# A change to a kernel

A Trainium2 kernel in raw Bass for eight cores. Each change is traced through the code before it is run; then its result is given, and at the end why.

## The inputs

The reference program's inputs, by name, type and shape, before any split over the cores:

~~~text
L0_attn_hidden_states: float32 [1, 2048, 128]
L0_attn_Wq: float32 [128, 128]
L0_attn_bq: float32 [128]
L0_attn_Wk: float32 [128, 128]
L0_attn_bk: float32 [128]
L0_attn_Wv: float32 [128, 128]
L0_attn_bv: float32 [128]
L0_attn_Wo: float32 [128, 128]
L0_attn_bo: float32 [128]
L0_attn_rel_W: float32 [3, 256]
L0_attn_rel_b: float32 [3]
L0_attn_logical_bias: float32 [16, 3]
L0_attn_gate_W: float32 [16, 128]
L0_attn_gate_b: float32 [16]
L0_ffn_Wr1: float32 [128, 64]
L0_ffn_br1: float32 [64]
L0_ffn_ln_scale: float32 [64]
L0_ffn_ln_bias: float32 [64]
L0_ffn_Wr2: float32 [64, 8]
L0_ffn_br2: float32 [8]
L0_ffn_W1: float32 [8, 128, 1024]
L0_ffn_b1: float32 [8, 1024]
L0_ffn_W2: float32 [8, 512, 128]
L0_ffn_b2: float32 [8, 128]
~~~

## The kernel

This version passes the check below. Parts that the changes do not touch are left out, as marked.

~~~python
from contextlib import ExitStack
from dataclasses import dataclass
import concourse.bass as bass
from concourse import mybir
F32 = mybir.dt.float32
F16 = mybir.dt.float16
I32 = mybir.dt.int32
ALU = mybir.AluOpType
ACT = mybir.ActivationFunctionType
AX_X = mybir.AxisListType.X
P = 128
NCORES = 8
S, D = 2048, 128
H, HD = 16, 8
T = S // P
OWN = S // NCORES
QT = OWN // P
NS = 512
# ... lines 19 to 27 left out
UNITS = OWN // UQ
STEPS = UNITS * T
# ... lines 30 to 42 left out
E, F = 8, 512
# ... lines 44 to 53 left out
LATER = [("wvT", D), ("woT", GH * D), ("bv", GH), ("bo", D), ("diag", IB), ("wr1", R1), ("br1", R1), ("lns", R1), ("lnb", R1),
         ("wr2", E), ("br2", E), ("b2", D), ("before", E * E), ("b1", E * 2 * FT)]
# ... lines 56 to 62 left out
def build(nc, x, consts, w1, w2, out):
# ... lines 64 to 66 left out
    with ctx:
# ... lines 68 to 71 left out
        psS = ctx.enter_context(nc.psum_tensor("psS", [P, 2, 2 * NS], F32))
        psO = ctx.enter_context(nc.psum_tensor("psO", [P, NS], F32))
        psM = ctx.enter_context(nc.psum_tensor("psM", [P, 2, NS], F32))
        psX = ctx.enter_context(nc.psum_tensor("psX", [P, NS], F32))
        banks = [psS[:, 0, 0:NS], psS[:, 0, NS:], psS[:, 1, 0:NS], psS[:, 1, NS:],
# ... lines 77 to 127 left out
def improve_root_beside(nc, pool, done, g, t):
    r, v, y = (g[name][:, t:t + 1] for name in ("rstd", "var", "newton"))
    for i in range(ROOT_TURNS):
        pool.wait_ge(done, 4 * i + 3)
        nc.gpsimd.tensor_tensor(y, r, r, ALU.mult).then_inc(done, 1)
        pool.wait_ge(done, 4 * i + 4)
        nc.gpsimd.tensor_tensor(y, y, v, ALU.mult).then_inc(done, 1)
        pool.wait_ge(done, 4 * i + 5)
        nc.gpsimd.tensor_scalar(y, y, -0.5, 1.5, ALU.mult, ALU.add).then_inc(done, 1)
        pool.wait_ge(done, 4 * i + 6)
        nc.gpsimd.tensor_tensor(r, r, y, ALU.mult).then_inc(done, 1)
ROOTED_STEPS = (6, 3 + 4 * ROOT_TURNS)
def layer(nc, sb, sem, g):
    C, xs, banks, cst = g["C"], g["xs"], g["banks"], g["cst"]
    psS, psO, psM, psX = g["psS"], g["psO"], g["psM"], g["psX"]
    stats, mv, rstd, offset = g["stats"], g["mv"], g["rstd"], g["offset"]
    p_dram, a_dram, w1, w2, out = g["p_dram"], g["a_dram"], g["w1"], g["w2"], g["out"]
    with ExitStack() as ctx:
# ... lines 146 to 158 left out
        ones = sb("ones", [P, P], F32, ctx)
# ... lines 160 to 195 left out
        lgt = sb("lgt", [P, QT, E], F32, ctx)
        pairs = sb("pairs", [P, E, E], F32, ctx)
        same = sb("same", [P, E, E], F32, ctx)
        chosen = sb("chosen", [P, QT, E], F32, ctx)
        row = sb("row", [P, QT], F32, ctx)
        apart = sb("apart", [P, QT, E], F32, ctx)
        wts = sb("wts", [P, QT, E], F32, ctx)
        down_wts = sb("down_wts", [P, QT, E], F32, ctx)
        wtT = sb("wtT", [E, QT, P], F32, ctx)
        b1s = sb("b1s", [P, E, 2 * FT], F32, ctx)
        G = sb("G", [P, PACE, P], F32, ctx)
        hid = sb("hid", [P, 2, FT, P], F32, ctx)
        w1p = prob[:, :, :, :, :].rearrange("p t c r k -> p (t c r k)").bitcast(F16).rearrange(
            "p (e a n) -> p e a n", e=E, a=2)
        w2s = pst[:, 1].rearrange("p b k -> p (b k)").bitcast(F32).rearrange("p (e n d) -> p e n d", e=E, n=FT)
# ... lines 211 to 240 left out
        VALUE_BANK = 4
# ... lines 242 to 244 left out
        BUSY_BANK = 0
# ... lines 246 to 248 left out
        HIDDEN = QT * E * FT
# ... lines 250 to 259 left out
        def hidden(n):
            rest, ft = divmod(n, FT)
            t, e = divmod(rest, E)
# ... lines 263 to 272 left out
        with nc.Block() as block:
            @block.sync
            def _(sp):
# ... lines 276 to 338 left out
                def load_w2(i):
# ... lines 340 to 343 left out
                    some = slice(i * E // W2_PIECES, (i + 1) * E // W2_PIECES)
# ... lines 345 to 397 left out
                for t in range(QT):
                    sp.wait_ge(s["acc"], E * (t + 1))
# ... lines 400 to 402 left out
            def _(pool):
                nc.gpsimd.memset(ones[:, :], 1.0).then_inc(s["w_small"], 1)
# ... lines 405 to 421 left out
                for r in range(3):
                    nc.gpsimd.tensor_scalar(dJb[:, r, :], ones[:, :], dJ[:, r:r + 1], 1.0, ALU.mult,
# ... lines 424 to 500 left out
                    lows(0, 1, r, 1, QUARTERS[1])
                diagonal(2)
                queries(3)
                diagonal(3)
                nc.gpsimd.tensor_tensor(xs[:, 0:QT, :], xs[:, 0:QT, :],
                                        C("bo").rearrange("p (a d) -> p a d", a=1).to_broadcast([P, QT, D]),
                                        ALU.add).then_inc(s["bo"], 1)
                b1 = C("b1").rearrange("p (e n) -> p e n", e=E)
                nc.gpsimd.tensor_copy(b1s[:, :, FT:], b1[:, :, FT:]).then_inc(s["b1_sc"], 1)
                nc.gpsimd.tensor_scalar(b1s[:, :, 0:FT], b1[:, :, 0:FT], WSCALE, 1.0, ALU.mult, ALU.mult).then_inc(s["b1_sc"], 1)
                def split_w1(e):
                    raw = w1raw[e % 2]
                    for half in range(2):
                        pool.wait_ge(s[f"w1_in{e % 2}{half}"], 16 * (e // 2 + 1))
                    pieces = [slice(i * W1_PIECE, (i + 1) * W1_PIECE) for i in range(W1_PIECES)]
                    for here in pieces:
                        nc.gpsimd.tensor_scalar(raw[:, here], raw[:, here], WSCALE, 1.0, ALU.mult, ALU.mult).then_inc(s["w_sc"], 1)
                    for i, here in enumerate(pieces):
                        pool.wait_ge(s["w_sc"], W1_PIECES * e + i + 1)
                        nc.gpsimd.tensor_copy(w1p[:, e, 0, here], raw[:, here]).then_inc(s["w_hi"], 1)
                    for i, here in enumerate(pieces):
                        pool.wait_ge(s["w_hi"], W1_PIECES * e + i + 1)
                        nc.gpsimd.tensor_tensor(w1p[:, e, 1, here], raw[:, here], w1p[:, e, 0, here],
                                                ALU.subtract).then_inc(s["w_lo"], 1)
                pool.wait_ge(s["lo"], place(1, 0))
                highs(1, 0)
                lows(1, 0)
                split_w1(0)
# ... lines 529 to 538 stand in the diff
                act.preload_act_table_set("natural_log_exp_and_others")
                def root(c):
                    rough_root(nc, act, s["rs"], g, slice(CT * c, CT * (c + 1)), ROOT_STEPS * c)
                def normalize(c):
                    act.wait_ge(s["rs"], ROOT_STEPS * (c + 1))
                    for t in range(CT * c + ON_DVE, CT * (c + 1)):
                        nc.scalar.activation(xn[:, t, :], xs[:, t, :], ACT.Identity, bias=offset[:, t:t + 1],
                                             scale=rstd[:, t:t + 1]).then_inc(s["xn_act"], 1)
                def tokens(c):
                    act.wait_ge(s["tr"], c + 1)
                    nc.scalar.copy(xT[:, cols(c)], banks[TRANSPOSED[c % 2]]).then_inc(s["xt"], 1)
                def high_keys(c):
                    act.wait_ge(s["kc"], c + 1)
                    nc.scalar.activation(kh[:, cols(c)], banks[KEYS[c]], ACT.Identity, bias=C("bkC")).then_inc(s["kh"], 1)
                def high_queries():
                    act.wait_ge(s["w_q"], 4)
                    for gr in range(GROUPS):
                        act.wait_ge(s["q_ps"], gr // 2 * 2 + 2)
                        nc.scalar.activation(qum[:, gr, :], banks[OWN_QUERIES[gr // 2]][:, gr % 2 * OWN:(gr % 2 + 1) * OWN],
                                             ACT.Identity, bias=bqm[:, gr:gr + 1], scale=C("qmask")).then_inc(s["qum"], 1)
                def relation_exps(c, t):
                    act.wait_ge(s["turn"], 3)
                    if c >= 2:
                        act.wait_ge(s[f"sum{t}"], c - 1)
                    for e in range(4):
                        row = 3 * c + LOGIT_ROW[e]
                        act.wait_ge(s["b_ps"], row + 1)
                        to = relation_sums(t, c)[:, e, :] if e < 2 else ex[:, t, c % 2, e - 2, :]
                        nc.scalar.activation(to, banks[row % 4], ACT.Exp, bias=turn[:, t, e:e + 1],
                                             scale=1.0 if e == 2 else -1.0).then_inc(s["ex"], 1)
                def logarithm(t, c, r, cols=WHOLE):
                    if (t, c) == (0, 1):
                        act.wait_ge(s["sum_last"], cols.stop // NS)
                    else:
                        act.wait_ge(s[f"sum{t}"], c * FC // HALVES + cols.stop // NS)
                    a = prob[:, t, c, r, cols]
                    nc.scalar.activation(a, a, ACT.Ln, bias=1.0).then_inc(s["ln"], 1)
                def probability(t, c, r, cols=WHOLE):
                    act.wait_ge(s["ln"], place(t, c, cols) + r + 1)
                    a = prob[:, t, c, r, cols]
                    nc.scalar.activation(a, a, ACT.Exp, scale=-1.0).then_inc(s["prob"], 1)
                def highs(t, c, r, cols):
                    act.wait_ge(s["prob"], place(t, c, cols) + r + 1)
                    nc.scalar.copy(parts_of(t, c)[:, r, 0, cols], prob[:, t, c, r, cols]).then_inc(s["hi"], 1)
                def probabilities(t, c, cols=WHOLE):
                    for step in (logarithm, probability, highs):
                        for r in range(2):
                            step(t, c, r, cols)
                def values(c):
                    act.wait_ge(s["v_ps"], c + 1)
                    nc.scalar.copy(V[:, CT * c:CT * (c + 1), :, 0:VW - 1],
                                   banks[VALUE_BANK].rearrange("p (t g n) -> p t g n", t=CT, g=H // VH)).then_inc(s["v"], 1)
                root(0)
                normalize(0)
                root(1)
                tokens(0)
                normalize(1)
                root(2)
                high_keys(0)
# ... lines 598 to 615 stand in the diff
                for t in range(QT):
                    relation_exps(1, t)
                probabilities(0, 0)
                values(0)
                relation_exps(2, 0)
                values(1)
                relation_exps(2, 1)
                def top_columns(n):
                    act.wait_ge(s["gate"], 3)
                    act.wait_ge(s["zero_sh"], 1)
                    act.wait_ge(s["sh_ps"], n)
                    for z in range(GH):
                        half = slice(z * UQ, (z + 1) * UQ)
                        nc.scalar.activation(
                            shpad[half, :, :].rearrange("p g (v r) -> p g v r", v=SIDES)[:, :, :, SHIFT_ROW + GH + z],
                            gtop[half, n, :].rearrange("p (g v) -> p g v", v=SIDES), ACT.Copy,
                            scale=-1.0).then_inc(s["sh_top"], 1)
                def shift_rows(n):
                    act.wait_ge(s["sh_ps"], n + 1)
                    act.wait_ge(s["qb"], n + 1)
                    row = SIDE + SHIFT_ROW
                    nc.scalar.activation(qb[row:row + SHIFT_ROWS, n].rearrange("p g z i -> p (g z i)"),
                                         psX[row:row + SHIFT_ROWS, :], ACT.Copy,
                                         scale=1.0 / SHIFT_UNIT).then_inc(s["shrow"], 1)
                values(2)
                top_columns(0)
                relation_exps(3, 0)
                for step in (logarithm, probability):
                    for r in range(2):
                        step(0, 1, r, QUARTERS[0])
                relation_exps(3, 1)
# ... lines 647 to 665 left out
                def copy_tokens(t):
                    act.wait_ge(s["xt2_ps"], t + 1)
                    nc.scalar.copy(xT2[:, t, :], banks[ROUTE[t]][:, 0:P]).then_inc(s["xt2"], 1)
                    act.wait_ge(s["xt2"], t + 1)
                    nc.scalar.copy(xp[:, 0, t, :], xT2[:, t, :]).then_inc(s["x_hi"], 1)
                def column_root(roots):
                    rough_root(nc, act, s[roots], g, slice(0, 1))
                def router_gelu(t):
                    if t == 0:
                        act.wait_ge(s["h0"], 9)
                        nc.scalar.activation(hu[:, :], hu[:, :], ACT.Exp, scale=-2.0 * GELU_SCALE).then_inc(s["gelu_exp"], 1)
                    else:
                        act.wait_ge(s["h1"], 6)
                        nc.scalar.activation(hg[:, 1, :], hr[:, 1, :], ACT.Gelu_apprx_tanh).then_inc(s["hg1"], 1)
                def copy_hidden(t):
                    act.wait_ge(s["hT_ps"], t + 1)
                    nc.scalar.copy(hT[:, t, :], banks[ROUTE[t]][0:R1, 2 * P:3 * P]).then_inc(s["hT"], 1)
                def sigmoid(t):
                    act.wait_ge(s[f"r{t}"], 10)
                    f, scale = ((ACT.Exp, -1.0), (ACT.Tanh, 0.5))[t]
                    nc.scalar.activation(apart[:, t, :], apart[:, t, :], f, scale=scale).then_inc(s["sig"], 1)
                def gelu(n):
                    t, e, ft, _ = hidden(n)
                    act.wait_ge(s["x2ps"], n + 1)
                    if n == 0:
                        act.wait_ge(s["b1_sc"], 2)
                    if n >= PACE:
                        act.wait_ge(s["hd"], n - PACE + 1)
                    nc.scalar.activation(G[:, n % PACE, :], banks[X2_BANKS[n % PACE]][:, 0:P], ACT.Gelu_apprx_tanh,
                                         bias=b1s[:, e, FT + ft:FT + ft + 1], scale=1.0 / WSCALE).then_inc(s["gl"], 1)
                shift_rows(0)
                for r in range(2):
                    highs(0, 1, r, QUARTERS[0])
# ... lines 699 to 709 stand in the diff
                    if n > 0 and j == 0:
                        copy_outputs(n - 1)
                    if n > 0 and j == OUT_TRANSPOSE_AT - 1:
                        copy_transposed(n - 1)
                    if j == SHIFT_AT and n + 1 < UNITS:
# ... lines 715 to 720 stand in the diff
                act.preload_act_table_set("gelu_apprx_tanh_and_others")
                copy_outputs(UNITS - 1)
                beside = {LAST_AT["copy_transposed"]: copy_transposed, LAST_AT["copy_tokens"]: copy_tokens,
                          LAST_AT["router_gelu"]: router_gelu, LAST_AT["copy_hidden"]: copy_hidden,
                          LAST_AT["sigmoid"]: sigmoid}
                for n in range(HIDDEN):
                    gelu(n)
                    if n in beside:
                        beside[n](UNITS - 1 if n == LAST_AT["copy_transposed"] else QT - 1)
            @block.vector
            def _(dve):
                def statistics(c):
                    dve.wait_ge(s[f"x{c}"], 16)
                    tiles = range(CT * c, CT * (c + 1))
                    for t in tiles:
                        nc.vector.bn_stats(stats[:, t, :], xs[:, t, :]).then_inc(s["bn"], 1)
                    for i, t in enumerate(tiles):
                        dve.wait_ge(s["bn"], 2 * CT * c + i + 1)
                        nc.vector.bn_aggr(mv[:, t, :], stats[:, t, :]).then_inc(s["bn"], 1)
                    if c > 0:
                        dve.wait_ge(s["rs"], ROOT_STEPS * (c - 1) + 1)
                    dve.wait_ge(s["bn"], 2 * CT * (c + 1))
                    return slice(CT * c, CT * (c + 1))
                def normalize(c):
                    tiles = slice(CT * c, CT * (c + 1))
                    dve.wait_ge(s["rs"], ROOT_STEPS * c + 6)
                    nc.vector.scalar_tensor_tensor(offset[:, tiles], mv[:, tiles, 0], -1.0, rstd[:, tiles], ALU.mult,
# ... lines 748 to 753 left out
                def low_keys(c):
                    dve.wait_ge(s["kh"], c + 1)
                    nc.vector.scalar_tensor_tensor(kl[:, cols(c)], banks[KEYS[c]], C("bkC"), kh[:, cols(c)], ALU.add,
                                                   ALU.subtract).then_inc(s["kl"], 1)
                tiles = statistics(0)
                variance_with_eps(nc, s["rs"], LN_EPS, g, tiles)
                def relation_terms():
                    dve.wait_ge(s["w_small"], 4)
                    nc.vector.scalar_tensor_tensor(dL[:, 2, :], dL[:, 0, :], 0.0, dL[:, 1, :], ALU.max, ALU.max).then_inc(s["w_top"], 1)
                    dve.wait_ge(s["nat_ps"], 1)
                    dve.wait_ge(s["w_nat"], 3)
                    nat = banks[NATURAL][:, 0:QT * (2 + H)].rearrange("p (t n) -> p t n", t=QT)
                    nc.vector.tensor_tensor(alpha[:, :, :], nat[:, :, 0:2],
                                            drb[:, :].rearrange("p (a n) -> p a n", a=1).to_broadcast([P, QT, 2]),
                                            ALU.add).then_inc(s["nat"], 1)
                    nc.vector.tensor_tensor(gate, nat[:, :, 2:],
                                            C("gateb").rearrange("p (a n) -> p a n", a=1).to_broadcast([P, QT, H]),
                                            ALU.add).then_inc(s["nat"], 1)
                    nat2 = banks[NATURAL][:, P:P + UNITS * HPS].rearrange("p (n h) -> p n h", n=UNITS)
                    nc.vector.tensor_tensor(gate2, nat2,
                                            C("gateb2").rearrange("p (a n) -> p a n", a=1).to_broadcast([P, UNITS, HPS]),
                                            ALU.add).then_inc(s["nat"], 1)
                    dve.wait_ge(s["nat"], 1)
                    nc.vector.tensor_scalar(turn[:, :, 0:2], alpha[:, :, :], -1.0, None, ALU.mult).then_inc(s["turn"], 1)
                    nc.vector.tensor_tensor(turn[:, :, 2], alpha[:, :, 1], alpha[:, :, 0], ALU.subtract).then_inc(s["turn"], 1)
                    nc.vector.tensor_tensor(turn[:, :, 3], alpha[:, :, 0], alpha[:, :, 1], ALU.subtract).then_inc(s["turn"], 1)
                for c in range(FC):
                    if c + 1 < FC:
                        tiles = statistics(c + 1)
# ... lines 783 to 793 stand in the diff
                                                   bqs[:, gr:gr + 1], qum[:, gr, :], ALU.add,
                                                   ALU.subtract).then_inc(s["qud"], 1)
                def sums(c):
                    dve.wait_ge(s["ex"], EXPS * c + 4)
                    a = relation_sums(0, c)
                    nc.vector.tensor_tensor(a, a, ex[:, 0, c % 2, :, :], ALU.add).then_inc(s["add0"], 1)
                    dve.wait_ge(s["add0"], c + 1)
                    nc.vector.tensor_scalar(a, a, CAP, None, ALU.min).then_inc(s["sum0"], 1)
                def maxima(lo, hi):
                    for m in range(lo, min(hi, MAXS)):
                        dve.wait_ge(s["mxs"], m + 1)
                        nc.vector.reduce_max(mx[:, m:m + 1], max_banks[m % len(max_banks)], AX_X).then_inc(s["mxused"], 1)
                def last_values():
                    dve.wait_ge(s["v_ps"], FC)
                    nc.vector.tensor_copy(V[:, CT * (FC - 1):, :, 0:VW - 1],
                                          banks[VALUE_BANK].rearrange("p (t g n) -> p t g n", t=CT, g=H // VH)).then_inc(s["v"], 1)
                def maximum(job):
                    if job.first:
                        dve.wait_ge(s["sh"], GH * job.unit)
                    dve.wait_ge(s["mxs"], job.done)
                    nc.vector.reduce_max(mx[:, job.m:job.m + 1], max_banks[job.bank], AX_X).then_inc(s["mxused"], 1)
                def shift(n):
                    dve.wait_ge(s["mxused"], MAXS * (n + 1))
                    dve.wait_ge(s["zero_sh"], 1)
                    if n > 0:
                        dve.wait_ge(s["sh_ps"], n)
                    for z in range(GH):
                        half = slice(z * UQ, (z + 1) * UQ)
# ... lines 822 to 855 left out
                def token_statistics(t):
# ... lines 857 to 859 left out
                    if t == 0:
                        variance_with_eps(nc, s["rs0"], LN_EPS, g, slice(0, 1))
# ... lines 862 to 872 left out
                def router_statistics(t):
                    dve.wait_ge(s["h_ps"], t + 1)
                    done = s[f"h{t}"]
                    nc.vector.tensor_tensor(hr[:, t, :], banks[ROUTE[t]][:, P:P + R1], C("br1"), ALU.add).then_inc(done, 1)
# ... lines 877 to 881 left out
                def router_variance(t):
                    dve.wait_ge(s[f"h{t}"], 3)
                    if t == 0:
                        variance_with_eps(nc, s["hrs0"], ROUTER_EPS, g, slice(0, 1))
# ... lines 886 to 913 left out
                def rank(t):
# ... lines 915 to 918 left out
                    nc.vector.tensor_tensor(l, banks[ROUTE[t]][:, 3 * P:3 * P + E], C("br2"), ALU.add).then_inc(done, 1)
                    dve.wait_ge(done, 1)
                    mine = l.rearrange("p (e a) -> p e a", a=1).to_broadcast([P, E, E])
                    other = l.rearrange("p (a e) -> p a e", a=1).to_broadcast([P, E, E])
# ... lines 923 to 928 left out
                    nc.vector.tensor_tensor(flat(same), flat(same), C("before"), ALU.mult).then_inc(done, 1)
# ... lines 930 to 939 left out
                def compare(t):
# ... lines 941 to 944 left out
                    nc.vector.scalar_tensor_tensor(apart[:, t, :], l, 2.0, row[:, t:t + 1].to_broadcast([P, E]), ALU.mult,
# ... lines 946 to 959 left out
                def copy_weights(t):
                    dve.wait_ge(s["wT_ps"], t + 1)
                    nc.vector.tensor_copy(wtT[:, t, :], banks[ROUTE[t]][0:E, 0:P]).then_inc(s["wT"], 1)
                def add_b2(t):
# ... lines 964 to 966 left out
                    nc.vector.tensor_tensor(xs[:, t, :], xs[:, t, :], banks[ROUTE[t]][:, 2 * P:3 * P], ALU.add).then_inc(s["b2_in"], 1)
                def gated_hidden(n):
# ... lines 969 to 973 left out
                    nc.vector.scalar_tensor_tensor(hid[:, to % 2, ft, :], banks[X1_BANKS[n % PACE]][:, 0:P],
                                                   b1s[:, e, ft:ft + 1], G[:, n % PACE, :], ALU.add,
                                                   ALU.mult).then_inc(s["hd"], 1)
                def gather(to):
                    t, e = divmod(to, E)
# ... lines 979 to 985 left out
                    nc.vector.scalar_tensor_tensor(xs[:, t, :], banks[SUM_BANK][:, 0:P], down_wts[:, t, e:e + 1], xs[:, t, :],
                                                   ALU.mult, ALU.add).then_inc(s["acc"], 1)
                sums(0)
                low_keys(2)
                maxima(0, 2)
                low_keys(3)
                maxima(2, 4)
                sums(1)
                maxima(4, MAXS)
# ... lines 995 to 997 left out
                for k in range(STEPS):
# ... lines 999 to 1014 left out
                    if k == ROUTE_AT["token_statistics"]:
                        token_statistics(0)
                    if k == ROUTE_AT["token_root"]:
                        improve_column(nc, dve, s["rs0"], g, 0)
                    if k == ROUTE_AT["normalize_tokens"]:
                        normalize_tokens(0)
                    if k == ROUTE_AT["low_tokens"]:
                        low_tokens(0)
                    if k == ROUTE_AT["router_statistics"]:
                        router_statistics(0)
                        router_variance(0)
                    if k == ROUTE_AT["normalize_router"]:
                        improve_column(nc, dve, s["hrs0"], g, 0)
                        normalize_router(0)
                        before_gelu()
                    if k == ROUTE_AT["after_gelu"]:
                        after_gelu()
                    if k == ROUTE_AT["rank"]:
                        rank(0)
                        count(0)
                        choose(0)
                        compare(0)
                    if k == ROUTE_AT["weigh"]:
                        weigh(0)
                last = QT - 1
                beside = {LAST_AT["residual"]: residual, LAST_AT["token_statistics"]: token_statistics,
                          LAST_AT["token_root"]: token_root, LAST_AT["normalize_tokens"]: normalize_tokens,
                          LAST_AT["low_tokens"]: low_tokens, LAST_AT["router_statistics"]: router_statistics,
                          LAST_AT["router_variance"]: router_variance, LAST_AT["router_root"]: router_root,
                          LAST_AT["normalize_router"]: normalize_router, LAST_AT["rank"]: rank, LAST_AT["count"]: count,
                          LAST_AT["choose"]: choose, LAST_AT["compare"]: compare, LAST_AT["weigh"]: weigh,
                          LAST_AT["copy_weights"]: copy_weights, LAST_AT["add_b2"]: add_b2}
                for n in range(HIDDEN):
                    t, e, ft, to = hidden(n)
                    gated_hidden(n)
                    if n == 0:
                        copy_weights(0)
                    if n == 2:
                        add_b2(0)
                    if n == LAST_AT["normalize"]:
                        normalize(UNITS - 1)
                    if n in beside:
                        beside[n](last)
                    if ft == FT - 2 and to > 0:
                        gather(to - 1)
                gather(QT * E - 1)
            @block.tensor
            def _(pe):
                pe.wait_ge(s["w_small"], 1)
                def spin(times):
                    for _ in range(times):
                        nc.tensor.matmul(banks[BUSY_BANK][:, 0:P], ones[:, :], ones[:, :], start=True, stop=True)
                def tokens(c):
                    for t in range(CT * c, CT * (c + 1)):
                        i = t - CT * c
                        if i < ON_DVE:
                            pe.wait_ge(s["xn"], ON_DVE * c + i + 1)
                        else:
                            pe.wait_ge(s["xn_act"], (CT - ON_DVE) * c + i - ON_DVE + 1)
                        if c >= 2 and t == CT * c:
                            pe.wait_ge(s["xt"], c - 1)
                        ins = nc.tensor.transpose(banks[TRANSPOSED[c % 2]][:, t % CT * P:(t % CT + 1) * P], xn[:, t, :], C("ident"))
                    ins.then_inc(s["tr"], 1)
                def keys(c):
                    pe.wait_ge(s["xt"], c + 1)
                    nc.tensor.matmul(banks[KEYS[c]], C("wkC"), xT[:, cols(c)], start=True, stop=True).then_inc(s["kc"], 1)
                def natural():
                    pe.wait_ge(s["w_nat"], 3)
                    for t in range(QT):
                        ins = nc.tensor.matmul(banks[NATURAL][:, t * (2 + H):(t + 1) * (2 + H)], xT[:, t * P:(t + 1) * P],
                                               wnat[:, 0:2 + H], start=True, stop=True)
                    for n in range(UNITS):
                        for z in range(GH):
                            ins = nc.tensor.matmul(banks[NATURAL][z * UQ:(z + 1) * UQ, P + n * HPS:P + (n + 1) * HPS],
                                                   xT[:, n * UQ:(n + 1) * UQ],
                                                   wnat[:, 2 + H + z * HPS:2 + H + (z + 1) * HPS], start=True, stop=True)
                    ins.then_inc(s["nat_ps"], 1)
                def own_queries():
                    pe.wait_ge(s["w_q"], 4)
                    for gr in range(GROUPS):
                        pe.wait_ge(s["kl"], gr // 2 + 1)
                        nc.tensor.matmul(banks[OWN_QUERIES[gr // 2]][:, gr % 2 * OWN:(gr % 2 + 1) * OWN], wqs[:, gr, :],
                                         xT[:, 0:OWN], start=True, stop=True).then_inc(s["q_ps"], 1)
                def logits(c, r):
                    row = 3 * c + r
                    if row == NATURAL:
                        pe.wait_ge(s["nat"], 3)
                    if row >= 4:
                        before = divmod(row - 4, 3)
                        pe.wait_ge(s["ex"], EXPS * before[0] + ROW_FREE[before[1]])
                    nc.tensor.matmul(banks[row % 4], dJb[:, r, :], xT[:, cols(c)], start=True, stop=True).then_inc(s["b_ps"], 1)
                def values(c):
# ... lines 1107 to 1110 left out
                    for t in range(CT):
                        ins = nc.tensor.matmul(banks[VALUE_BANK][:, t * P:(t + 1) * P],
# ... lines 1113 to 1119 left out
                def maxima(lo, hi):
                    for m in range(lo, hi):
                        if m == 0:
                            pe.wait_ge(s["qb"], 1)
                        if m == THIRD:
                            pe.wait_ge(s["kl"], 3)
                        if m >= len(max_banks):
                            pe.wait_ge(s["mxused"], m - len(max_banks) + 1)
                        max_product(0, m, max_banks[m % len(max_banks)])
                def maximum(job):
# ... lines 1130 to 1132 left out
                    max_product(job.unit, job.m, max_banks[job.bank])
                def keep_busy(bank, times, width=NS):
                    for _ in range(times):
                        nc.tensor.matmul(banks[bank][:, 0:width], kst[:, 0, 0:P], kst[:, 0, 0:width], start=True, stop=True)
# ... lines 1137 to 1247 left out
                def transpose_tokens(t):
# ... lines 1249 to 1251 left out
                    nc.tensor.transpose(banks[ROUTE[t]][:, 0:P], xn2[:, t, :], C("ident")).then_inc(s["xt2_ps"], 1)
                def router_hidden(t):
                    pe.wait_ge(s["xt2"], t + 1)
                    nc.tensor.matmul(banks[ROUTE[t]][:, P:P + R1], xT2[:, t, :], C("wr1"), start=True, stop=True).then_inc(s["h_ps"], 1)
                def transpose_hidden(t):
                    pe.wait_ge(s[f"hg{t}"], 1)
                    nc.tensor.transpose(banks[ROUTE[t]][0:R1, 2 * P:3 * P], hg[:, t, :], C("ident")).then_inc(s["hT_ps"], 1)
                def router_logits(t):
                    pe.wait_ge(s["hT"], t + 1)
                    nc.tensor.matmul(banks[ROUTE[t]][:, 3 * P:3 * P + E], hT[:, t, :], C("wr2")[0:R1, :],
                                     start=True, stop=True).then_inc(s["l_ps"], 1)
                def transpose_weights(t):
                    pe.wait_ge(s[f"w{t}"], 1)
                    nc.tensor.transpose(banks[ROUTE[t]][0:E, 0:P], wts[:, t, :], C("ident")).then_inc(s["wT_ps"], 1)
                def weighted_b2(t):
                    pe.wait_ge(s["wT"], t + 1)
                    nc.tensor.matmul(banks[ROUTE[t]][:, 2 * P:3 * P], wtT[:, t, :], C("b2")[0:E, :],
                                     start=True, stop=True).then_inc(s["b2_ps"], 1)
                def up(n):
                    t, e, ft, _ = hidden(n)
# ... lines 1272 to 1275 left out
                    if n < 2:
                        pe.wait_ge(s["exps"], STEPS - 1 + n)
                    if n == 2:
                        pe.wait_ge(s["osb"], UNITS)
                    for half, done, used, bank in ((1, "x2ps", "gl", X2_BANKS[n % PACE]), (0, "x1ps", "hd", X1_BANKS[n % PACE])):
# ... lines 1281 to 1283 left out
                        for k, (wpart, xpart) in enumerate(((0, 0), (0, 1), (1, 0))):
                            ins = nc.tensor.matmul(banks[bank][:, 0:P], w1p[:, e, wpart, here], xp[:, xpart, t, :],
                                                   start=k == 0, stop=k == 2)
                        ins.then_inc(s[done], 1)
                def down(to, ft):
                    t, e = divmod(to, E)
                    pe.wait_ge(s["hd"], FT * to + ft + 1)
                    if t == 0 and e % (E // W2_PIECES) == 0 and ft == 0:
                        pe.wait_ge(s["w2_in"], 16 * (e * W2_PIECES // E + 1))
                    if to == 0 and ft == 0:
                        pe.wait_ge(s["b2_in"], 1)
                    if to > 0 and ft == 0:
                        pe.wait_ge(s["acc"], to)
                    ins = nc.tensor.matmul(banks[SUM_BANK][:, 0:P], hid[:, to % 2, ft, :], w2s[:, e, ft, :],
                                           start=ft == 0, stop=ft == FT - 1)
                    if ft == FT - 1:
                        ins.then_inc(s["yps"], 1)
                spin(SPIN[0])
                pe.wait_ge(s["bn"], 2 * CT)
                spin(SPIN[1])
                pe.wait_ge(s["rs"], ROOT_STEPS - 1)
                spin(SPIN[2])
                pe.wait_ge(s["first"], 16)
                tokens(0)
                spin(SPIN[3])
                keys(0)
                natural()
                tokens(1)
                pe.wait_ge(s["w_rel"], 3)
# ... lines 1313 to 1332 stand in the diff
                maxima(7, 8)
                pe.wait_ge(s["later"], 16)
                values(0)
                maxima(8, 10)
                logits(2, 2)
                maxima(10, 13)
                logits(3, 0)
                pe.wait_ge(s["k_in1"], K_INS)
                maxima(13, 17)
                values(1)
                maxima(17, 22)
                values(2)
                maxima(22, 24)
                logits(3, 1)
                maxima(24, 26)
                logits(3, 2)
                maxima(26, 28)
                values(3)
                for m in range(28, MAXS):
                    maxima(m, m + 1)
                    keep_busy(BUSY_BANK, WARM[0])
                pe.wait_ge(s["v_ones"], 1)
                pe.wait_ge(s["ex"], EXPS * FC)
                keep_busy(BUSY_BANK, WARM[1])
                shift_transpose(0)
                keep_busy(BUSY_BANK, WARM[2])
                for k in range(2):
                    own_biases(k)
                beside = {ROUTE_AT["transpose_tokens"]: transpose_tokens, ROUTE_AT["router_hidden"]: router_hidden,
                          ROUTE_AT["transpose_hidden"]: transpose_hidden, ROUTE_AT["router_logits"]: router_logits}
                for k in range(STEPS):
# ... lines 1364 to 1392 left out
                    if k in beside:
                        beside[k](0)
                other_biases(STEPS - 1)
                times_v(STEPS - 2)
                up(0)
                times_v(STEPS - 1)
                up(1)
                outputs(UNITS - 1)
                beside = {LAST_AT["out_transpose"]: out_transpose, LAST_AT["out_project"]: out_project,
# ... lines 1402 to 1404 left out
                for n in range(2, HIDDEN):
# ... lines 1406 to 1414 left out
                    if n in beside:
                        beside[n](UNITS - 1 if n == LAST_AT["out_transpose"] else QT - 1)
                for part in range(FT):
                    down(QT * E - 1, part)
# ... lines 1419 to 1428 left out
class Maximum:
    unit: int
    m: int
    bank: int
    first: bool
    free: int
    done: int
def maxima_jobs():
    at, done, used = [[] for _ in range(STEPS)], MAXS, [MAXS, MAXS, MAXS]
    for n in range(1, UNITS):
        begin = 0 if n == 1 else T * (n - 2) + SHIFT_AT
        lone = LONE_AT if n == 1 else ()
        pairs = PAIRS - len(lone) // SIDES
        for p in range(pairs):
            k = begin + p
            places = [(SIDES * p + v, v) for v in (1, 0)]
            if k in lone:
                places.append((SIDES * pairs + lone.index(k), THIRD))
            for m, bank in places:
                done += 1
                at[k].append(Maximum(n, m, bank, not at[k] and p == 0, used[bank], done))
                used[bank] = done
    return at
MAXIMA_AT = maxima_jobs()
ROUTE_AT = {"token_statistics": 41, "token_root": 43, "normalize_tokens": 44, "transpose_tokens": 46, "copy_tokens": 46,
            "low_tokens": 47, "router_hidden": 48, "router_statistics": 48, "normalize_router": 50, "router_gelu": 54,
            "after_gelu": 54, "transpose_hidden": 57, "copy_hidden": 57, "router_logits": 58, "rank": 58, "sigmoid": 62,
            "weigh": 62}
LAST_AT = {"normalize": 1, "out_transpose": 4, "copy_transposed": 4, "out_project": 5, "residual": 5, "token_statistics": 6,
           "token_root": 7, "normalize_tokens": 13, "transpose_tokens": 15, "copy_tokens": 15, "low_tokens": 16,
           "router_hidden": 17, "router_statistics": 17, "router_variance": 18, "router_root": 19, "normalize_router": 25,
           "router_gelu": 27, "transpose_hidden": 29, "copy_hidden": 29, "router_logits": 31, "rank": 31, "count": 32,
           "choose": 33, "compare": 34, "sigmoid": 36, "weigh": 37, "transpose_weights": 40, "copy_weights": 40,
           "weighted_b2": 43, "add_b2": 43}
WARM = (2, 3, 4)
SPIN = (16, 9, 3, 2)
B2_BEFORE = (LAST_AT["add_b2"] - 2) // FT
DOWN_AT = ((), (0, 1), (2, 3), ())
_NAMES = ["attn_Wq", "attn_bq", "attn_Wk", "attn_bk", "attn_Wv", "attn_bv", "attn_Wo", "attn_bo", "attn_rel_W",
          "attn_rel_b", "attn_logical_bias", "attn_gate_W", "attn_gate_b", "ffn_Wr1", "ffn_br1", "ffn_ln_scale",
          "ffn_ln_bias", "ffn_Wr2", "ffn_br2", "ffn_b1", "ffn_b2"]
def kernel(**inputs):
    import numpy as np
    import concourse.bacc as bacc
    from concourse.bass_utils import run_bass_kernel_spmd
    g = {n: np.asarray(inputs["L0_" + n]) for n in _NAMES}
    packed = np.zeros((P, N_CONST), np.float32)
    def put(name, a):
        packed[:, AT[name]] = a
    put("wvT", g["attn_Wv"].T)
    def by_tile(a):
        return a.reshape(SIDES, GROUPS, GH, HD, -1)
    put("wkC", by_tile(g["attn_Wk"]).transpose(0, 2, 3, 1, 4).reshape(D, D).T)
    put("bkC", by_tile(g["attn_bk"]).transpose(0, 2, 3, 1, 4).reshape(D, 1))
    wo = g["attn_Wo"].T.reshape(VP, GH, HD, D).transpose(0, 2, 1, 3)
    packed[:VP * HD, AT["woT"]] = wo.reshape(VP * HD, GH * D)
    def by_side(a):
        return a.reshape(SIDES, GROUPS, GH, -1).transpose(2, 1, 0, 3)
    gate_w = by_side(g["attn_gate_W"]).reshape(H, D)
    put("gateT", np.concatenate([g["attn_gate_W"], gate_w]).T)
    put("relI", g["attn_rel_W"][:, :D].T)
    put("relJ", g["attn_rel_W"][:, D:].T)
    wq = by_tile(g["attn_Wq"]).reshape(SIDES, GROUPS, PIECE, D).transpose(1, 0, 2, 3)
    bq = by_tile(g["attn_bq"]).reshape(SIDES, GROUPS, PIECE, 1).transpose(1, 0, 2, 3)
    wq_rows = np.zeros((GROUPS, SIDES, 4, PIECE, D), np.float32)
    bq_rows = np.zeros((GROUPS, SIDES, 4, PIECE, 1), np.float32)
    for piece in (0, 1, 3):
        wq_rows[:, :, piece] = wq
        bq_rows[:, :, piece] = bq
# ... lines 1498 to 1520 left out
    packed[:E, AT["b2"]] = g["ffn_b2"]
    put("before", np.tri(E, E, -1, dtype=np.float32).reshape(1, -1))
    put("b1", g["ffn_b1"].reshape(E, 2 * FT, P).transpose(2, 0, 1).reshape(P, -1))
# ... lines 1524 to 1533 left out
~~~

## The check

Each version is built for the chip and then run in the instruction-level simulator with its race detector on. The run must end, and the outputs must be finite and agree with the reference within bounds. A version can fail by a data race, a semaphore race, a deadlock, NaN or inf, wrong values, a read of memory that it has not written, or a refusal by the build. The simulator fills memory that was never written with NaN and refuses most reads of bytes that still belong to an earlier tile.

## Change 1, to the kernel above

~~~diff
--- before.py
+++ after.py
@@ -529,10 +529,11 @@
                 highs(1, 1)
                 lows(1, 1)
                 pool.wait_ge(s["lo"], place(1, 1) + 2)
-                for e in range(1, E):
+                for e in range(1, E - 1):
                     split_w1(e)
-                for roots in ("rs1", "hrs1"):
-                    improve_root_beside(nc, pool, s[roots], g, QT - 1)
+                improve_root_beside(nc, pool, s["rs1"], g, QT - 1)
+                split_w1(E - 1)
+                improve_root_beside(nc, pool, s["hrs1"], g, QT - 1)
             @block.scalar
             def _(act):
                 act.dma_start(cst[:, 0:N_FIRST], g["consts"][:, 0:N_FIRST]).then_inc(s["first"], 16)
@@ -598,18 +599,18 @@
                 tokens(1)
                 normalize(2)
                 root(3)
+                high_keys(1)
                 act.wait_ge(s["nat"], 3)
                 nc.scalar.activation(gates[:, :], gates[:, :], ACT.Exp, scale=-1.0).then_inc(s["gexp"], 1)
                 act.wait_ge(s["gexp"], 1)
                 nc.scalar.activation(gates[:, :], gates[:, :], ACT.Ln, bias=1.0).then_inc(s["gexp"], 1)
                 act.wait_ge(s["gexp"], 2)
                 nc.scalar.activation(gates[:, :], gates[:, :], ACT.Exp, scale=-1.0).then_inc(s["gexp"], 1)
-                high_keys(1)
                 tokens(2)
                 normalize(3)
-                relation_exps(0, 0)
                 high_queries()
                 tokens(3)
+                relation_exps(0, 0)
                 high_keys(2)
                 relation_exps(0, 1)
                 high_keys(3)
@@ -699,11 +700,13 @@
                 top_columns(1)
                 pieces = [(step, 0, 1, r, QUARTERS[1]) for step in (logarithm, probability, highs) for r in range(2)]
                 pieces += [(step, 1, c, r) for c in range(HALVES) for step in (logarithm, probability) for r in range(2)]
-                beside = dict(zip((0, 1, 2, 3, 4, 5, 7, 8, 10, 11, 13, 15, 17, 19), pieces))
-                beside.update({ROUTE_AT["copy_tokens"]: (copy_tokens, 0), ROUTE_AT["router_gelu"]: (router_gelu, 0),
-                               ROUTE_AT["copy_hidden"]: (copy_hidden, 0), ROUTE_AT["sigmoid"]: (sigmoid, 0),
-                               ROUTE_AT["token_statistics"] + 1: (column_root, "rs0"),
-                               ROUTE_AT["router_statistics"] + 1: (column_root, "hrs0")})
+                pieces_at = [[] for _ in range(STEPS)]
+                for k, piece in zip((0, 0, 1, 1, 2, 3, 7, 8, 10, 11, 13, 15, 17, 19), pieces):
+                    pieces_at[k].append(piece)
+                beside = {ROUTE_AT["copy_tokens"]: (copy_tokens, 0), ROUTE_AT["router_gelu"]: (router_gelu, 0),
+                          ROUTE_AT["copy_hidden"]: (copy_hidden, 0), ROUTE_AT["sigmoid"]: (sigmoid, 0),
+                          ROUTE_AT["token_statistics"] + 1: (column_root, "rs0"),
+                          ROUTE_AT["router_statistics"] + 1: (column_root, "hrs0")}
                 for k in range(STEPS):
                     n, j = divmod(k, T)
                     exps(k)
@@ -715,6 +718,8 @@
                         shift_rows(n + 1)
                         if n + 2 < UNITS:
                             top_columns(n + 2)
+                    for step, *which in pieces_at[k]:
+                        step(*which)
                     if k in beside:
                         step, *which = beside[k]
                         step(*which)
@@ -783,11 +788,11 @@
                     if c == 3:
                         relation_terms()
                         low_keys(0)
+                        low_keys(1)
                     root(c)
                     normalize(c)
                     if c + 1 < FC:
                         variance_with_eps(nc, s["rs"], LN_EPS, g, tiles)
-                low_keys(1)
                 for gr in range(GROUPS):
                     dve.wait_ge(s["qum"], gr // 2 * 2 + 2)
                     nc.vector.scalar_tensor_tensor(qud[:, gr, :], banks[OWN_QUERIES[gr // 2]][:, gr % 2 * OWN:(gr % 2 + 1) * OWN],
@@ -1313,20 +1318,19 @@
                 logits(0, 0)
                 keys(1)
                 tokens(2)
-                for r in range(1, 3):
-                    logits(0, r)
+                logits(0, 1)
                 own_queries()
                 tokens(3)
+                logits(0, 2)
                 keys(2)
                 keys(3)
                 logits(1, 0)
+                logits(1, 1)
                 pe.wait_ge(s["kl"], 2)
                 pe.wait_ge(s["k_in0"], K_INS)
                 maxima(0, 2)
-                logits(1, 1)
-                maxima(2, 3)
                 logits(1, 2)
-                maxima(3, 5)
+                maxima(2, 5)
                 logits(2, 0)
                 maxima(5, 7)
                 logits(2, 1)
~~~

### Trace

**Step 1. Hunks in order.**
- Pool tail: `improve_root_beside(rs1)` moves between `split_w1(6)` and `split_w1(7)`; `hrs1` stays last. Touches `rstd`, `var`, `newton` column 1, `rs1`, `hrs1`, `w_sc/w_hi/w_lo`.
- ACT head: `high_keys(1)` moves before the `gates` chain; `relation_exps(0, 0)` moves after `high_queries()` and `tokens(3)`. Touches `kh`, `gexp`, `ex`, `qum`, `xt`.
- ACT unit loop: 14 pieces move from a dict to lists, at k = 0,0,1,1,2,3,7,8,10,11,13,15,17,19. Touches `ln`, `prob`, `hi`.
- The loop gains a line that runs them, ahead of `beside`.
- DVE: `low_keys(1)` moves into `c == 3`, before `root(3)`. Touches `kl`, `banks[KEYS[1]]`.
- PE: `logits(0, 2)` goes after `tokens(3)`, `logits(1, 1)` before `maxima(0, 2)`, `logits(1, 2)` before m = 2. Touches banks 2, 0, 1 and `b_ps`.

**Step 2. Can `low_keys(1)` before `root(3)` close a cycle?** It waits `kh >= 2`, so ACT `high_keys(1)` must finish. Before it, ACT has `root(2)`, `high_keys(0)`, `tokens(1)`, `normalize(2)`, `root(3)`.
- `normalize(2)` waits `rs >= 3*ROOT_STEPS`, finished by DVE's c = 2 trip.
- `root(3)` on ACT needs the variance of chunk 3, issued by DVE at the end of trip c = 2 (`if c + 1 < FC: variance_with_eps`), ahead of trip 3. It is the rough root only; DVE's own `root(3)` refines it later, and the next ACT wait on all of `rs` for chunk 3 is `normalize(3)`, after `high_keys(1)`.
- `high_keys(1)` waits `kc >= 2`, from PE `keys(1)`. PE before it: `natural()`, `tokens(1)`, `w_rel` 3, `logits(0, 0)`. `tokens(1)` needs `xn` and `xn_act` of chunk 1, complete after trip 1. Were `NATURAL` 0, `logits(0, 0)` would wait `nat >= 3`; `relation_terms()` runs before both low-key calls, so that also resolves. The producer of `dJb` is pool; its waits are left out.

DVE then moves to `root(3)` and `normalize(3)`. No cycle in the printed lines.

**Step 3. ACT from `high_keys(1)` on.** `gates` waits `nat >= 3`, met. `tokens(2)` waits `tr >= 3`; PE `tokens(2)` follows `keys(1)` and needs chunk 2 and `xt >= 1`. `normalize(3)` waits `rs >= 4*ROOT_STEPS`, which DVE reaches after `low_keys(1)`. `high_queries()` waits `q_ps` 2, then 4; PE `own_queries()` waits `kl` 1 for gr 0,1 and `kl` 2 for gr 2,3. Both come before any DVE wait on `qum`. `tokens(3)` waits `tr >= 4`; PE's turn needs chunk 3 of `xn`, from DVE `normalize(3)` ahead of the `qud` loop, and `xn_act` from ACT `normalize(3)`, plus `xt >= 2`. All have producers earlier on their queues.

**Step 4. `relation_exps(0, 0)` and the later `logits(0, 2)`.** Its waits are `turn >= 3` (in `relation_terms`) and `b_ps` up to 3. PE now issues the third row after `tokens(3)`, and ACT does not wait for that row before supplying `tokens(3)` with anything: `normalize(3)` precedes it. With ACT's old order, the `b_ps` wait would sit ahead of `high_queries()`; the two moves agree. PE `keys(2)` needs `xt` 3 and `keys(3)` needs `xt` 4, both incremented before `relation_exps(0, 0)`.

**Step 5. `logits(1, 1)` before `maxima(0, 2)`.** Row 4, bank 0: `divmod(0, 3)` = (0, 0), so the wait is `ex >= ROW_FREE[0]`. The value is left out; it can only lie within the 8 exps of c = 0, four per tile. ACT reaches all 8 after `high_keys(2)`, which needs `kc >= 3`, and `keys(2)` is earlier on PE. Bank 0 is therefore released by `ex` whichever place the matmul takes.
Row 5, bank 1, waits `ROW_FREE[1]`; row 6, bank 2, waits `ROW_FREE[2]`. The order of `b_ps` stays 0,1,2,3,4,5, so `b_ps >= row + 1` still names the same row.

**Step 6. The maxima against DVE.** DVE order is `sums(0)` (ex 4), `low_keys(2)` (kh 3), `maxima(0, 2)`, `low_keys(3)` (kh 4), `maxima(2, 4)`, `sums(1)` (ex 12), the rest. PE: m = 0,1, then row 5, then m = 2,3,4. An m equal to `THIRD` waits `kl >= 3`, reached without any maximum. With three banks, m = 3 waits `mxused` 1 and m = 4 waits 2, both from DVE's first two. `sums(1)` needs row 5, which now comes even earlier. ACT `relation_exps(1, 0)` follows `high_keys(3)`, whose `kc` 4 is before row 3 on PE. The chain is open at every link.

**Step 7. PSUM ownership for the moved matmuls.** Does bank 2 hold something else while `logits(0, 2)` is late? Previously row 2 sat in bank 2 across `own_queries()` and `tokens(3)` with its readers later, so those two cannot use bank 2 without having spoilt it. `keys(2)` and `keys(3)` still come after row 2. If `NATURAL` is 2, `row == NATURAL` still gives the wait. For `KEYS[1]`: ACT reads it, increments `kh`, DVE waits `kh >= 2`, and `own_queries` gr 2 waits `kl >= 2`. The reads by ACT and DVE of that bank do not overlap, as the Trainium skill's PSUM page requires of two engines in one bank and quadrant. The `kl` order remains 0, 1, 2, 3.

**Step 8. Pieces.** 6 + 8 = 14 pieces against 14 positions, none dropped by `zip`. Order is kept, so `ln`, `prob` and `hi` count as before. At k = 0 both logarithms wait the same `sum_last` value, `cols.stop // NS`, which r = 0 already awaited at k = 0. At k = 1 the probabilities wait `ln` place + 1 and + 2, incremented by those two; at k = 2,3 the highs wait `prob`. These waits matter, since queue order alone does not make a same-engine result visible. The target `parts_of(0, 1)` in `QUARTERS[1]` is written two steps earlier; its placement is left out, yet the same function writes `QUARTERS[0]` ahead of the loop with no other guard. The `ROUTE_AT` entries start at 42 and collided with no piece.

**Step 9. Pool tail.** `HIDDEN` = 2·8·4 = 64, taking FT = F/P = 4. `rs1` gets its first steps at DVE n = 6 and 7, experts 0 and 1, needing `up(7)` and `split_w1(1)` only. Expert 7 is first needed at n = 28. Pool waits for n near 7, then splits expert 7; nothing printed before n = 7 waits for it. Its raw buffer `w1raw[1]` reloads after expert 5. `normalize_tokens` at n = 13 needs `rs1`, now sooner.
`hrs1` shares `newton` column 1 and `rstd` column 1: DVE's router variance at n = 18 comes after `normalize_tokens`, itself tied to the finished `rs1` turns, so pool's wait on `hrs1 >= 3` orders reuse. Each pool turn waits on its predecessor's increment, meeting the Trainium skill's GPSIMD rule for Pool instructions.

**Step 10. Weighing.** No operand, shape or allocation changes, and every moved block keeps its waits. The riskiest new access is `low_keys(1)` inside `c == 3`; `variance_with_eps` at the end of trip 2, ahead of ACT `root(3)` and `high_keys(1)`, closes it. Residual risk lies in hidden waits of SP and pool and in `parts_of`. The forecast is that this version passes.

Verdict before the run: it passes the check (chance of passing: 90 in 100).

### Result

The version passed the check. It also gave the right result on a Trainium2 chip.

## Why change 1 passed

A near version failed with a data race:

~~~text
PsumBankConflict: PSUM bank conflict (core 0): PE WRITE(psO) and the earlier Activation READ(psO) both use PSUM bank 4, partitions 0-31, and nothing orders them: the earlier instruction is Activation instruction #40 and engine PE is only synchronized with Activation instructions through #36.
Prior Instruction I-640 : ACT Activation wait:S[a_kc]>=4 out=[dt.float16@pst_set+9728:[[16384, 128], [1, 512]]] in=[dt.float32@psO_set:[[512, 128], [1, 512]], dt.float32@cst_set+256:[[1963, 128], [1, 1]], 1, 0] func=ActivationFunctionType.Identity  update:S[a_kh]++1
[cut]
~~~

From that version to this one:

~~~diff
--- before.py
+++ after.py
@@ -1067,7 +1067,7 @@
             def _(pe):
                 pe.wait_ge(s["w_small"], 1)
-                def spin(times, bank=BUSY_BANK):
+                def spin(times):
                     for _ in range(times):
-                        nc.tensor.matmul(banks[bank][:, 0:P], ones[:, :], ones[:, :], start=True, stop=True)
+                        nc.tensor.matmul(banks[BUSY_BANK][:, 0:P], ones[:, :], ones[:, :], start=True, stop=True)
                 def tokens(c):
                     for t in range(CT * c, CT * (c + 1)):
@@ -1327,5 +1327,4 @@
                 logits(1, 0)
                 logits(1, 1)
-                spin(SPIN[4], VALUE_BANK)
                 pe.wait_ge(s["kl"], 2)
                 pe.wait_ge(s["k_in0"], K_INS)
@@ -1467,5 +1466,5 @@
            "weighted_b2": 43, "add_b2": 43}
 WARM = (2, 3, 4)
-SPIN = (16, 9, 3, 2, 3)
+SPIN = (16, 9, 3, 2)
 B2_BEFORE = (LAST_AT["add_b2"] - 2) // FT
 DOWN_AT = ((), (0, 1), (2, 3), ())
~~~

The moved `logits(1, 1)` and `logits(1, 2)` reuse PSUM while ACT and DVE may still read the banks of `keys(2)` and `keys(3)`. The moved `logits(0, 2)` does not: it follows `own_queries()`, which waits for `kl` 2, and it precedes `keys(2)`. `logits` keeps `pe.wait_ge(s["ex"], EXPS * before[0] + ROW_FREE[before[1]])` from row 4 on, and `keys(2)`, `keys(3)` wait only for `xt`, which ACT's `tokens(3)` gives before `relation_exps(0, 0)`. DVE's earlier `low_keys(1)` gives `kl` 2 without needing its own `root(3)`.

The near version shows what that `ex` wait does not cover. Its `spin(SPIN[4], VALUE_BANK)` wrote bank 4 right after `logits(1, 1)`. The message names the earlier reader: an Identity activation waiting `a_kc>=4`, which is `high_keys(3)`, so `keys(3)` used bank 4. PE was ordered with ACT only through #36, and the read is #40. ACT issues the four exps of `relation_exps(0, 1)` just before `high_keys(3)`, so #36 is likely the first of them, reached by the `ex` wait.

Without the spin, the next printed write by name to that bank is `values(0)`, behind `maxima(7, 8)`. Its `mxused` waits need DVE maxima that follow `low_keys(3)`, which waits `kh` 4. This assumes three `max_banks`, none of them bank 4; that list and the waits in `values` are left out. That two engines must not use one bank and quadrant at once is the Trainium skill's PSUM rule; the missing order comes from the message.

The trace in hindsight. The forecast was right. Steps 2 to 6 decided it by following `kl`, `kh`, `xt` and `ex` through the new order. The trace asked about reuse only for the logit banks 0, 1 and 2 and for `KEYS[1]`; it never examined bank 4, which `keys(3)` fills, and step 6 listed the `mxused` waits without using them for that bank.

Step 9 is false in "needing `up(7)` and `split_w1(1)` only": the token statistics at n = 6 also come after `out_transpose` at 4, `out_project` at 5 and `residual` at 5. These do not need expert 7 in the printed lines, so the conclusion stands. The same sentence is also wrong in "experts 0 and 1": with `FT` = 4, n = 6 and n = 7 both belong to expert 1.

Steps 7 and 8 rested on left-out bank lists and `parts_of`, and step 5 on the unprinted `ROW_FREE`. The pass settles those doubts for this version in the simulator; the separate chip result was right too.

To carry over. When matmuls are moved or added on PE between key products and value products, check for each bank written that PE has waited, directly or through a later increment of another engine that has itself waited, for the last ACT and DVE read of that bank; of the activations, an `ex` wait covers only those issued up to that exp.
